# Pool engine ordering between the split group-norm writes and the corner gathers, in a two-layer deformable convolution kernel

A Trainium2 kernel in raw Bass, reviewed for correctness before it was run.

## The reference

~~~python
import numpy as np
import jax
import jax.numpy as jnp
def _softmax(x, axis=-1):
    return jax.nn.softmax(x, axis=axis)
def _gelu(x):
    return jax.nn.gelu(x, approximate=True)
def _silu(x):
    return jax.nn.silu(x)
def _sigmoid(x):
    return jax.nn.sigmoid(x)
def _layernorm(x, axis=-1, eps=1e-05):
    m = jnp.mean(x, axis=axis, keepdims=True)
    v = jnp.var(x, axis=axis, keepdims=True)
    return (x - m) / jnp.sqrt(v + eps)
def _scatter_add(tgt, idx, src, axis=0):
    return tgt.at[idx].add(src)
def _segment_sum(src, seg, n):
    return jax.ops.segment_sum(src, seg, n)
kernel_name = 'mk_conv_preact_d2_conv_nchw128_r4_fb5ca2'
def setup_inputs(seed: int=0):
    np.random.seed(seed)
    _w = jnp.asarray
    def _rec_inputs():
        import jax
        import jax.numpy as jnp
        _gk = jax.random.key(seed)
        x = -0.0003929 + 0.9999 * jax.random.normal(jax.random.fold_in(_gk, 1), (2, 32, 64, 64), jnp.float32)
        return x
    x = _rec_inputs()
    def _L0_conv_setup():
        import jax, jax.numpy as jnp
        import numpy as np
        B, D, H, W, K = (2, 32, 64, 64, 4)
        OFFSET_SCALE = 1.0
        BN_EPS = 1e-05
        def conv2d(x, w, b=None, pad='SAME'):
            y = jax.lax.conv_general_dilated(x, w, (1, 1), pad, dimension_numbers=('NCHW', 'OIHW', 'NCHW'))
            if b is not None:
                y = y + b[None, :, None, None]
            return y
        def grid_sample_border(img, gx, gy):
            b, d, h, w = img.shape
            x = jnp.clip((gx + 1.0) * 0.5 * (w - 1), 0.0, w - 1)
            y = jnp.clip((gy + 1.0) * 0.5 * (h - 1), 0.0, h - 1)
            x0f = jnp.floor(x)
            y0f = jnp.floor(y)
            wx = x - x0f
            wy = y - y0f
            x0 = x0f.astype(jnp.int32)
            y0 = y0f.astype(jnp.int32)
            x1 = jnp.minimum(x0 + 1, w - 1)
            y1 = jnp.minimum(y0 + 1, h - 1)
            imgT = jnp.transpose(img, (0, 2, 3, 1))
            bidx = jnp.arange(b)[:, None, None, None]
            def gather(yi, xi):
                return imgT[bidx, yi, xi]
            out = gather(y0, x0) * ((1 - wx) * (1 - wy))[..., None] + gather(y0, x1) * (wx * (1 - wy))[..., None] + gather(y1, x0) * ((1 - wx) * wy)[..., None] + gather(y1, x1) * (wx * wy)[..., None]
            return out
        key = jax.random.key(seed)
        ks = jax.random.split(key, 6)
        return {'bev': jax.random.normal(ks[0], (B, D, H, W), jnp.float32), 'offset_w': jax.random.normal(ks[1], (2 * K, D, 3, 3), jnp.float32) * 0.02, 'offset_b': jax.random.normal(ks[2], (2 * K,), jnp.float32) * 0.02, 'weight_w': jax.random.normal(ks[3], (K, D, 3, 3), jnp.float32) * 0.05, 'weight_b': jnp.zeros((K,), jnp.float32), 'proj_w': jax.random.normal(ks[4], (D, D, 1, 1), jnp.float32) * (1.0 / np.sqrt(D)), 'bn_gamma': jnp.ones((D,), jnp.float32), 'bn_beta': jnp.zeros((D,), jnp.float32)}
    _L0_conv_all = _L0_conv_setup()
    _L0_conv_in = {k: v for k, v in _L0_conv_all.items() if k in ('offset_w', 'offset_b', 'weight_w', 'weight_b', 'proj_w', 'bn_gamma', 'bn_beta')}
    del _L0_conv_all
    def _L1_conv_setup():
        import jax, jax.numpy as jnp
        import numpy as np
        KS = 3
        N = KS * KS
        PAD = 1
        def _conv2d(x, w, b=None, stride=1, padding=0):
            out = jax.lax.conv_general_dilated(x, w, (stride, stride), [(padding, padding), (padding, padding)], dimension_numbers=('NCHW', 'OIHW', 'NCHW'))
            if b is not None:
                out = out + b[None, :, None, None]
            return out
        key = jax.random.key(seed)
        ks = jax.random.split(key, 4)
        c_i, c_o, B, H, W = (32, 32, 2, 32, 32)
        s = 1.0 / np.sqrt(c_i * KS * KS)
        return {'x': jax.random.normal(ks[0], (B, c_i, H, W), jnp.float32), 'w_p': jax.random.normal(ks[1], (2 * N, c_i, KS, KS), jnp.float32) * s, 'b_p': jnp.zeros((2 * N,), jnp.float32), 'w_m': jax.random.normal(ks[2], (N, c_i, KS, KS), jnp.float32) * s, 'b_m': jnp.zeros((N,), jnp.float32), 'w_conv': jax.random.normal(ks[3], (c_o, c_i, KS, KS), jnp.float32) * s}
    _L1_conv_all = _L1_conv_setup()
    _L1_conv_in = {k: v for k, v in _L1_conv_all.items() if k in ('w_p', 'b_p', 'w_m', 'b_m', 'w_conv')}
    del _L1_conv_all
    return {'x': x, 'L0_conv_offset_w': _L0_conv_in['offset_w'], 'L0_conv_offset_b': _L0_conv_in['offset_b'], 'L0_conv_weight_w': _L0_conv_in['weight_w'], 'L0_conv_weight_b': _L0_conv_in['weight_b'], 'L0_conv_proj_w': _L0_conv_in['proj_w'], 'L0_conv_bn_gamma': _L0_conv_in['bn_gamma'], 'L0_conv_bn_beta': _L0_conv_in['bn_beta'], 'L1_conv_w_p': _L1_conv_in['w_p'], 'L1_conv_b_p': _L1_conv_in['b_p'], 'L1_conv_w_m': _L1_conv_in['w_m'], 'L1_conv_b_m': _L1_conv_in['b_m'], 'L1_conv_w_conv': _L1_conv_in['w_conv']}
def reference(x, L0_conv_offset_w, L0_conv_offset_b, L0_conv_weight_w, L0_conv_weight_b, L0_conv_proj_w, L0_conv_bn_gamma, L0_conv_bn_beta, L1_conv_w_p, L1_conv_b_p, L1_conv_w_m, L1_conv_b_m, L1_conv_w_conv):
    import jax
    import jax.numpy as jnp
    def _L0_conv_ref(bev, offset_w, offset_b, weight_w, weight_b, proj_w, bn_gamma, bn_beta):
        import jax, jax.numpy as jnp
        import numpy as np
        B, D, H, W, K = (2, 32, 64, 64, 4)
        OFFSET_SCALE = 1.0
        BN_EPS = 1e-05
        def conv2d(x, w, b=None, pad='SAME'):
            y = jax.lax.conv_general_dilated(x, w, (1, 1), pad, dimension_numbers=('NCHW', 'OIHW', 'NCHW'))
            if b is not None:
                y = y + b[None, :, None, None]
            return y
        def grid_sample_border(img, gx, gy):
            b, d, h, w = img.shape
            x = jnp.clip((gx + 1.0) * 0.5 * (w - 1), 0.0, w - 1)
            y = jnp.clip((gy + 1.0) * 0.5 * (h - 1), 0.0, h - 1)
            x0f = jnp.floor(x)
            y0f = jnp.floor(y)
            wx = x - x0f
            wy = y - y0f
            x0 = x0f.astype(jnp.int32)
            y0 = y0f.astype(jnp.int32)
            x1 = jnp.minimum(x0 + 1, w - 1)
            y1 = jnp.minimum(y0 + 1, h - 1)
            imgT = jnp.transpose(img, (0, 2, 3, 1))
            bidx = jnp.arange(b)[:, None, None, None]
            def gather(yi, xi):
                return imgT[bidx, yi, xi]
            out = gather(y0, x0) * ((1 - wx) * (1 - wy))[..., None] + gather(y0, x1) * (wx * (1 - wy))[..., None] + gather(y1, x0) * ((1 - wx) * wy)[..., None] + gather(y1, x1) * (wx * wy)[..., None]
            return out
        b, d, h, w = bev.shape
        offsets = conv2d(bev, offset_w, offset_b) * OFFSET_SCALE
        w_logits = conv2d(bev, weight_w, weight_b)
        attn = jax.nn.softmax(w_logits, axis=1)
        xs = jnp.linspace(-1.0, 1.0, w)
        ys = jnp.linspace(-1.0, 1.0, h)
        base_x = xs[:, None] * jnp.ones((1, h), jnp.float32)
        base_y = jnp.ones((w, 1), jnp.float32) * ys[None, :]
        off = offsets.reshape(b, K, 2, h, w)
        dx = off[:, :, 0]
        dy = off[:, :, 1]
        dx_n = dx * (2.0 / (w - 1)) if w > 1 else dx * 0.0
        dy_n = dy * (2.0 / (h - 1)) if h > 1 else dy * 0.0
        gx = base_x[None, None] + dx_n
        gy = base_y[None, None] + dy_n
        sampled = grid_sample_border(bev, gx, gy)
        aggregated = jnp.einsum('bkhwd,bkhw->bdhw', sampled, attn)
        y = conv2d(aggregated, proj_w)
        mean = jnp.mean(y, axis=(0, 2, 3), keepdims=True)
        var = jnp.mean((y - mean) ** 2, axis=(0, 2, 3), keepdims=True)
        y = (y - mean) * jax.lax.rsqrt(var + BN_EPS)
        y = y * bn_gamma[None, :, None, None] + bn_beta[None, :, None, None]
        return jax.nn.gelu(y, approximate=False)
    def _L1_conv_ref(x, w_p, b_p, w_m, b_m, w_conv):
        import jax, jax.numpy as jnp
        import numpy as np
        KS = 3
        N = KS * KS
        PAD = 1
        def _conv2d(x, w, b=None, stride=1, padding=0):
            out = jax.lax.conv_general_dilated(x, w, (stride, stride), [(padding, padding), (padding, padding)], dimension_numbers=('NCHW', 'OIHW', 'NCHW'))
            if b is not None:
                out = out + b[None, :, None, None]
            return out
        b, c, h, w = x.shape
        offset = _conv2d(x, w_p, b_p, padding=1)
        m = jax.nn.sigmoid(_conv2d(x, w_m, b_m, padding=1))
        xp = jnp.pad(x, ((0, 0), (0, 0), (PAD, PAD), (PAD, PAD)))
        Hp, Wp = (h + 2 * PAD, w + 2 * PAD)
        r = np.arange(-(KS - 1) // 2, (KS - 1) // 2 + 1)
        pnx, pny = np.meshgrid(r, r, indexing='ij')
        p_n = jnp.asarray(np.concatenate([pnx.ravel(), pny.ravel()]), jnp.float32)
        p0x = np.tile(np.arange(1, h + 1)[:, None], (1, w))
        p0y = np.tile(np.arange(1, w + 1)[None, :], (h, 1))
        p_0 = jnp.asarray(np.concatenate([np.tile(p0x[None], (N, 1, 1)), np.tile(p0y[None], (N, 1, 1))], 0), jnp.float32)
        p = offset + p_0[None] + p_n[None, :, None, None]
        p = jnp.transpose(p, (0, 2, 3, 1))
        px, py = (p[..., :N], p[..., N:])
        fx = jnp.floor(jax.lax.stop_gradient(px))
        fy = jnp.floor(jax.lax.stop_gradient(py))
        q_lt_x = jnp.clip(fx, 0, Hp - 1).astype(jnp.int32)
        q_lt_y = jnp.clip(fy, 0, Wp - 1).astype(jnp.int32)
        q_rb_x = jnp.clip(fx + 1, 0, Hp - 1).astype(jnp.int32)
        q_rb_y = jnp.clip(fy + 1, 0, Wp - 1).astype(jnp.int32)
        px = jnp.clip(px, 0, Hp - 1)
        py = jnp.clip(py, 0, Wp - 1)
        g_lt = (1 + (q_lt_x - px)) * (1 + (q_lt_y - py))
        g_rb = (1 - (q_rb_x - px)) * (1 - (q_rb_y - py))
        g_lb = (1 + (q_lt_x - px)) * (1 - (q_rb_y - py))
        g_rt = (1 - (q_rb_x - px)) * (1 + (q_lt_y - py))
        x_flat = xp.reshape(b, c, Hp * Wp)
        def gather(qx, qy):
            idx = (qx * Wp + qy).reshape(b, 1, h * w * N)
            return jnp.take_along_axis(x_flat, idx, axis=2).reshape(b, c, h, w, N)
        x_off = g_lt[:, None] * gather(q_lt_x, q_lt_y) + g_rb[:, None] * gather(q_rb_x, q_rb_y) + g_lb[:, None] * gather(q_lt_x, q_rb_y) + g_rt[:, None] * gather(q_rb_x, q_lt_y)
        x_off = x_off * jnp.transpose(m, (0, 2, 3, 1))[:, None]
        x_off = x_off.reshape(b, c, h, w, KS, KS).transpose(0, 1, 2, 4, 3, 5)
        x_off = x_off.reshape(b, c, h * KS, w * KS)
        return _conv2d(x_off, w_conv, None, stride=KS, padding=0)
    def _gn(v, G=32, eps=1e-05):
        B_, C_, H_, W_ = v.shape
        g = v.reshape(B_, G, C_ // G, H_, W_)
        m = jnp.mean(g, axis=(2, 3, 4), keepdims=True)
        s = jnp.var(g, axis=(2, 3, 4), keepdims=True)
        return ((g - m) / jnp.sqrt(s + eps)).reshape(v.shape)
    def _ln_c(v, eps=1e-06):
        m = jnp.mean(v, axis=1, keepdims=True)
        s = jnp.var(v, axis=1, keepdims=True)
        return (v - m) / jnp.sqrt(s + eps)
    def _ln_t(v, eps=1e-05):
        m = jnp.mean(v, axis=-1, keepdims=True)
        s = jnp.var(v, axis=-1, keepdims=True)
        return (v - m) / jnp.sqrt(s + eps)
    def _to_tokens(v):
        B_, C_, H_, W_ = v.shape
        return v.reshape(B_, C_, H_ * W_).transpose(0, 2, 1)
    def _from_tokens(t, like):
        B_, C_, H_, W_ = like.shape
        return t.transpose(0, 2, 1).reshape(B_, C_, H_, W_)
    x = x + _L0_conv_ref(_gn(x), L0_conv_offset_w, L0_conv_offset_b, L0_conv_weight_w, L0_conv_weight_b, L0_conv_proj_w, L0_conv_bn_gamma, L0_conv_bn_beta)
    x = x + _L1_conv_ref(_gn(x), L1_conv_w_p, L1_conv_b_p, L1_conv_w_m, L1_conv_b_m, L1_conv_w_conv)
    return x
_drawn_inputs = setup_inputs
def setup_inputs(seed=0):
    import zlib
    import numpy as np
    out = dict(_drawn_inputs(seed))
    spreads = {'L0_conv_weight_b': (0.0, 0.8),
     'L0_conv_bn_gamma': (1.0, 0.2),
     'L0_conv_bn_beta': (0.0, 0.1),
     'L1_conv_b_p': (0.0, 0.1),
     'L1_conv_b_m': (0.0, 0.8)}
    factors = {'L0_conv_offset_b': 3.072}
    for name, (base, spread) in spreads.items():
        noise = np.random.default_rng([zlib.crc32(name.encode()), seed]).standard_normal(out[name].shape)
        drawn = base * np.exp(spread * noise) if base else spread * noise
        out[name] = jnp.asarray(drawn.astype(out[name].dtype))
    for name, factor in factors.items():
        out[name] = (out[name] * factor).astype(out[name].dtype)
    return out
~~~

## The kernel before

This version failed with a data race:

~~~text
RaceCondition: Serialization hazard (Pool instruction with Q7 core 0 reading SBUF partitions 32-47 then Pool instruction with Q7 core 2 reading SBUF partitions 32-47): the earlier instruction is Pool instruction #9 and engine Pool is only synchronized with Pool instructions through #8 when the current instruction issues; two Q7 cores both reading, or both writing, the same 16 SBUF partitions at the same time can corrupt data and hang the Pool engine (seen on trn2 hardware). Make the Pool engine wait for the earlier instruction's completion before it issues the current one.
Earlier instruction:
I-199 :  PL TensorScalarPtr wait:S[affine]>=2 out=[dt.float32@xn_set+283206:[[8712, 32], [66, 64], [1, 64]]] in=[dt.float32@raw_set+266240:[[8192, 32], [1, 4096]], dt.float32@aff_set+194:[[6, 32], [1, 1]], dt.float32@aff_set+195:[[6, 32], [1, 1]]] op0=AluOpType.mult reverse0=False op1=AluOpType.add reverse1=False apply_transpose=False is_tensor_scalar_addr=False is_scalar_tensor_tensor=False is_tensor_tensor_scan=False negate_second_output=False  update:S[norm_pool]++1
Current instruction:
I-220 :  PL DMACopy out=[dt.float32@got0_set:[[1152, 128], [1, 128]]] in=[dt.float32@table0_set:[[128, 8704], [1, 128]], dt.uint32@idx_set:[[72, 128], [1, 1]], R[Pool_last_index_218]] queue=qPoolDynamic mode=Copy oob_is_err=True cce_op=AluOpType.bypass single_packet=False ant_dge_precooked=False  update:S[arrived00]+=16
~~~

~~~python
from contextlib import ExitStack
import concourse.bass as bass
from concourse import mybir
ALU = mybir.AluOpType
ACT = mybir.ActivationFunctionType
F32 = mybir.dt.float32
I32 = mybir.dt.int32
U32 = mybir.dt.uint32
AX_X = mybir.AxisListType.X
P = 128
B, C, H, W = 2, 32, 64, 64
HW = H * W
CORNERS = P // C
WP = W + 2
FLAT = (H + 2) * WP
TT = 4
GPIX = TT * P
GROWS = GPIX // W
GB = HW // GPIX
NG = B * GB
TAB = 34 * P
NCHUNK = -(-TAB // GPIX)
S_OF = (4, 9)
HI_OF = (W - 1, W + 1)
GN_EPS = 1e-5
BN_EPS = 1e-5
def chunk_tiles(c):
    return min(TT, TAB // P - c * TT)
def sent(slot, n):
    return (n + 1 - slot) // 2
def build(nc, x, conv_w0, conv_w1, bias0, bias1, grid0, grid1, rows, corner_base, proj_bd, w4, gamma, beta,
          ident, corner_fold, out):
    with ExitStack() as ctx:
        def sb(name, shape, dt=F32):
            return ctx.enter_context(nc.sbuf_tensor(name, shape, dt))
        def psum(name, shape):
            return ctx.enter_context(nc.psum_tensor(name, shape, F32))
        def sem(name):
            return ctx.enter_context(nc.semaphore(name))
        table = [nc.dram_tensor(f"table{l}", [B * TAB, P], F32, kind="Internal").ap() for l in range(2)]
        raw = sb("raw", [P, B, HW])
        xn = sb("xn", [P, B, FLAT])
        y0 = sb("y0", [P, NG, GPIX])
        wconv = [sb(f"wconv{l}", [P, 4, 3 * S_OF[l]]) for l in range(2)]
        bias = [sb(f"bias{l}", [3 * S_OF[l], 1]) for l in range(2)]
        conv_out = sb("conv_out", [3 * 9, GPIX])
        grid = [sb(f"grid{l}", [P, 3 * S_OF[l]]) for l in range(2)]
        rowpos = sb("rowpos", [P, NG * TT])
        tbase = sb("tbase", [P, 2, NG])
        pbd = sb("pbd", [P, P])
        w4sb = sb("w4sb", [P, 9, C])
        gam = sb("gam", [P, 1])
        bet = sb("bet", [P, 1])
        idn = sb("idn", [P, P])
        stats = sb("stats", [P, NG, 6])
        mv = sb("mv", [P, 3, 2])
        std = sb("std", [P, 3])
        aff = sb("aff", [P, 3, 2])
        trow = sb("trow", [P, 2, TT, P])
        coord = sb("coord", [P, 2, TT * 3 * 9])
        pos = sb("pos", [P, 2 * TT * 9])
        rnd = sb("rnd", [P, 2 * TT * 9], I32)
        over = sb("over", [P, 2 * TT * 9])
        flo = sb("flo", [P, 2 * TT * 9])
        frac = sb("frac", [P, 2 * TT * 9 * 2])
        rowidx = sb("rowidx", [P, TT * 9])
        idx = sb("idx", [P, 2, TT * 9], U32)
        wgt = sb("wgt", [P, 2, TT * 9 * 4])
        soft = sb("soft", [P, 3, TT])
        shifted = sb("shifted", [P, 2, TT * 4])
        mod = sb("mod", [P, 2, TT * 9])
        modn = sb("modn", [P, TT * 9])
        got = [sb(f"got{t}", [P, 9 * P]) for t in range(TT)]
        prod = sb("prod", [P, 2, 9 * P])
        ysum = sb("ysum", [P, 2, P])
        ysumT = sb("ysumT", [P, GPIX])
        fold = sb("fold", [P, P])
        sampT = sb("sampT", [P, 9, GPIX])
        fin = sb("fin", [C, 2, GPIX])
        ps_tab = [psum(f"ps_tab{k}", [P, GPIX]) for k in range(2)]
        ps_raw = psum("ps_raw", [3 * 9, GPIX])
        ps_conv = psum("ps_conv", [P, 2, TT, 3 * 9])
        ps_x = [psum(f"ps_x{k}", [P, GPIX]) for k in range(3)]
        ps_o = psum("ps_o", [P, GPIX])
        x_in = [sem(f"x_in{b}") for b in range(B)]
        const_in = sem("const_in")
        pads_zero = sem("pads_zero")
        dve_step = sem("dve_step")
        slot_taken = sem("slot_taken")
        bias_full = sem("bias_full")
        gn_var = sem("gn_var")
        gn_std = sem("gn_std")
        affine = sem("affine")
        norm_act = sem("norm_act")
        norm_dve = sem("norm_dve")
        norm_pool = sem("norm_pool")
        tab_mm = sem("tab_mm")
        tab_copied = sem("tab_copied")
        slot_out = [sem(f"slot_out{k}") for k in range(2)]
        conv_raw = sem("conv_raw")
        conv_sb = sem("conv_sb")
        conv_mm = sem("conv_mm")
        conv_read = sem("conv_read")
        logit = sem("logit")
        gate = sem("gate")
        index = sem("index")
        arrived = [[sem(f"arrived{l}{t}") for t in range(TT)] for l in range(2)]
        used = sem("used")
        summed = sem("summed")
        y_mm = sem("y_mm")
        y_turned = sem("y_turned")
        ysumT_copied = sem("ysumT_copied")
        y_copied = sem("y_copied")
        y_stats = sem("y_stats")
        gelu = sem("gelu")
        x1 = sem("x1")
        trans = sem("trans")
        trans_copied = sem("trans_copied")
        out_mm = sem("out_mm")
        out_copied = sem("out_copied")
        stored = [sem(f"stored{k}") for k in range(2)]
        block = ctx.enter_context(nc.Block())
        NCONST = 16
        def shifted_view(b, g):
            dy, dx = g // 2, g % 2
            v = xn[C * g:C * (g + 1), b, :].rearrange("p (r c) -> p r c", c=WP)
            return v[:, 1 - dy:1 - dy + H, 1 - dx:1 - dx + W]
        def raw_view(b, g):
            return raw[C * g:C * (g + 1), b, :].rearrange("p (r c) -> p r c", c=W)
        @block.sync
        def _(sp):
            for b in range(B):
                for g in range(CORNERS):
                    sp.dma_start(raw[C * g:C * (g + 1), b, :],
                                 x[b].rearrange("c h w -> c (h w)")).then_inc(x_in[b], 16)
            n = 0
            for l in range(2):
                for b in range(B):
                    for c in range(NCHUNK):
                        nt = chunk_tiles(c)
                        sp.wait_ge(tab_copied, n + 1)
                        r0 = b * TAB + c * GPIX
                        sp.dma_start(table[l][r0:r0 + nt * P, :].rearrange("(t p) w -> p t w", p=P),
                                     trow[:, n % 2, 0:nt, :]).then_inc(slot_out[n % 2], 16)
                        n += 1
            for b in range(B):
                with sp.Fori(0, GB // 2) as i:
                    for u in range(2):
                        sp.wait_ge(out_copied, b * GB + 2 * i + u + 1)
                        sp.dma_start(out[b].rearrange("c h w -> c (h w)")[:, bass.ds((2 * i + u) * GPIX, GPIX)],
                                     fin[:, u, :]).then_inc(stored[u], 16)
            for u in range(2):
                sp.wait_ge(stored[u], 16 * NG // 2)
        @block.gpsimd
        def _(pool):
            step = [0]
            def normalise(b, k):
                pool.wait_ge(affine, k)
                for g in (1,):
                    nc.gpsimd.tensor_scalar(shifted_view(b, g), raw_view(b, g), aff[C * g:C * (g + 1), b, 0:1],
                                            aff[C * g:C * (g + 1), b, 1:2], ALU.mult,
                                            ALU.add).then_inc(norm_pool, 1)
            nc.gpsimd.memset(xn[:, 0, :], 0.0).then_inc(pads_zero, 1)
            nc.gpsimd.memset(xn[:, 1, :], 0.0).then_inc(pads_zero, 1)
            for l in range(2):
                S = S_OF[l]
                for b in range(B):
                    pool.wait_ge(pads_zero, 2)
                    normalise(b, 3 * l + b + 1)
                for b in range(B):
                    for k in range(2):
                        pool.wait_ge(slot_out[k], 16 * sent(k, (l * B + b + 1) * NCHUNK))
                    with pool.Fori(0, GB // 2) as i:
                        for u in range(2):
                            g = b * GB + 2 * i + u
                            pool.wait_ge(index, l * NG + g + 1)
                            for t in range(TT):
                                pool.wait_ge(used, (l * NG + g) * TT + t + 1)
                                pool.sem_inc(slot_taken, 1)
                                for s in range(S):
                                    k = t * S + s
                                    pool.indirect_dma_start(
                                        got[t][:, s * P:(s + 1) * P], None, table[l],
                                        bass.IndirectOffsetOnAxis(ap=idx[:, u, k:k + 1], axis=0),
                                    ).then_inc(arrived[l][t], 16)
        @block.scalar
        def _(act):
            for dst, src in ([(wconv[0][:], conv_w0), (wconv[1][:], conv_w1), (pbd[:], proj_bd), (idn[:], ident), (fold[:], corner_fold),
                              (bias[0][:], bias0), (bias[1][:], bias1),
                              (grid[0][:], grid0), (grid[1][:], grid1), (rowpos[:], rows),
                              (tbase[:], corner_base), (w4sb[:], w4)]):
                act.dma_start(dst, src).then_inc(const_in, 16)
            for g in range(2):
                act.dma_start(gam[64 * g:64 * (g + 1), :], gamma).then_inc(const_in, 16)
                act.dma_start(bet[64 * g:64 * (g + 1), :], beta).then_inc(const_in, 16)
            def root(n, col):
                act.wait_ge(gn_var, n)
                nc.scalar.activation(std[:, col:col + 1], mv[:, col, 1:2], ACT.Sqrt).then_inc(gn_std, 1)
            def normalise(b, k):
                act.wait_ge(pads_zero, 2)
                act.wait_ge(affine, k)
                for g in (0, 2):
                    nc.scalar.activation(shifted_view(b, g), raw_view(b, g), ACT.Identity,
                                         bias=aff[C * g:C * (g + 1), b, 1:2],
                                         scale=aff[C * g:C * (g + 1), b, 0:1]).then_inc(norm_act, 1)
            def copy_table(l, b):
                for c in range(NCHUNK):
                    n = (l * B + b) * NCHUNK + c
                    nt = chunk_tiles(c)
                    act.wait_ge(tab_mm, n + 1)
                    if n >= 2:
                        act.wait_ge(slot_out[n % 2], 16 * sent(n % 2, n))
                    nc.scalar.activation(trow[:, n % 2, 0:nt, :],
                                         ps_tab[n % 2][:, 0:nt * P].rearrange("p (t w) -> p t w", w=P),
                                         ACT.Copy).then_inc(tab_copied, 1)
            def copy_conv(l, g):
                N = 3 * S_OF[l]
                act.wait_ge(conv_raw, l * NG + g + 1)
                if not (isinstance(g, int) and l * NG + g == 0):
                    act.wait_ge(conv_mm, l * NG + g)
                nc.scalar.activation(conv_out[0:N, :], ps_raw[0:N, :], ACT.Identity,
                                     bias=bias[l][:, 0:1]).then_inc(conv_sb, 1)
            act.wait_ge(const_in, 16 * NCONST)
            root(1, 0)
            root(2, 1)
            normalise(0, 1)
            normalise(1, 2)
            copy_table(0, 0)
            def exps(g, u):
                act.wait_ge(logit, g + 1)
                nc.scalar.activation(mod[:, u, 0:TT * 4], shifted[:, u, :], ACT.Exp).then_inc(gate, 1)
            for g in range(2):
                copy_conv(0, g)
                exps(g, g)
            copy_table(0, 1)
            def copy_y(g):
                act.wait_ge(y_turned, TT * (g + 1))
                nc.scalar.activation(ysumT[:], ps_x[0][:, :], ACT.Copy).then_inc(ysumT_copied, 1)
                act.wait_ge(y_mm, g + 1)
                nc.scalar.activation(y0[:, bass.ds(g, 1), :].rearrange("p a n -> p (a n)"), ps_x[2][:, :],
                                     ACT.Copy).then_inc(y_copied, 1)
            with act.Fori(0, NG // 2 - 1) as i:
                for u in range(2):
                    copy_conv(0, 2 * i + u + 2)
                    copy_y(2 * i + u)
                    exps(2 * i + u + 2, u)
            copy_y(NG - 2)
            copy_y(NG - 1)
            root(3, 2)
            act.wait_ge(affine, 3)
            for g in range(NG):
                nc.scalar.activation(y0[:, g, :], y0[:, g, :], ACT.Gelu, bias=aff[:, 2, 1:2],
                                     scale=aff[:, 2, 0:1]).then_inc(gelu, 1)
            root(4, 0)
            root(5, 1)
            normalise(0, 4)
            normalise(1, 5)
            copy_table(1, 0)
            def sigmoids(g, u):
                act.wait_ge(logit, NG + g + 1)
                nc.scalar.activation(mod[:, u, :].rearrange("p (t s) -> p t s", s=9),
                                     coord[:, u, :].rearrange("p (t n) -> p t n", n=27)[:, :, 18:27],
                                     ACT.Sigmoid).then_inc(gate, 1)
            def copy_samples(g, u):
                for t in range(TT):
                    for j in range(3):
                        act.wait_ge(trans, (g * TT + t) * 3 + j + 1)
                        nc.scalar.activation(sampT[:, 3 * j:3 * j + 3, t * P:(t + 1) * P],
                                             ps_x[j][:, 0:3 * P].rearrange("p (k n) -> p k n", k=3),
                                             ACT.Copy).then_inc(trans_copied, 1)
            def copy_out(g, u, free):
                act.wait_ge(out_mm, g + 1)
                if free is not None:
                    act.wait_ge(stored[u], free)
                nc.scalar.activation(fin[:, u, :], ps_o[0:C, :], ACT.Copy).then_inc(out_copied, 1)
            for g in range(2):
                copy_conv(1, g)
                sigmoids(g, g)
            copy_table(1, 1)
            for u in range(2):
                copy_conv(1, u + 2)
                copy_samples(u, u)
                sigmoids(u + 2, u)
                copy_out(u, u, None)
            with act.Fori(1, NG // 2 - 1) as i:
                for u in range(2):
                    copy_conv(1, 2 * i + u + 2)
                    copy_samples(2 * i + u, u)
                    sigmoids(2 * i + u + 2, u)
                    copy_out(2 * i + u, u, i * 16)
            for u in range(2):
                copy_samples(NG - 2 + u, u)
                copy_out(NG - 2 + u, u, 16 * (NG // 2 - 1))
        @block.tensor
        def _(pe):
            def normalised(l, b):
                pe.wait_ge(norm_act, 2 * (l * B + b + 1))
                pe.wait_ge(norm_dve, l * B + b + 1)
                pe.wait_ge(norm_pool, l * B + b + 1)
            def make_table(l, b):
                normalised(l, b)
                for c in range(NCHUNK):
                    n = (l * B + b) * NCHUNK + c
                    if n >= 2:
                        pe.wait_ge(tab_copied, n - 1)
                    for t in range(chunk_tiles(c)):
                        dst = ps_tab[n % 2][:, t * P:(t + 1) * P]
                        src = xn[:, b, (c * TT + t) * P:(c * TT + t + 1) * P]
                        if l == 0:
                            last = nc.tensor.matmul(dst, src, pbd[:], start=True, stop=True)
                        else:
                            last = nc.tensor.transpose(dst, src, idn[:])
                    last.then_inc(tab_mm, 1)
            def convolve(l, g):
                b, r = g // GB, (g % GB) * GROWS
                if g % GB < 2:
                    normalised(l, b)
                n = l * NG + g
                if n >= 1:
                    pe.wait_ge(conv_sb, n)
                v = xn[:, b, :].rearrange("p (r c) -> p r c", c=WP)
                for k in range(4):
                    ty, tx = 2 * (k // 2), 2 * (k % 2)
                    last = nc.tensor.matmul(ps_raw[0:3 * S_OF[l], :], wconv[l][:, k, :],
                                            v[:, r + ty:r + ty + GROWS, tx:tx + W], start=(k == 0), stop=(k == 3))
                last.then_inc(conv_raw, 1)
            def turn_conv(l, g):
                N = 3 * S_OF[l]
                n = l * NG + g
                pe.wait_ge(conv_sb, n + 1)
                if n >= 2:
                    pe.wait_ge(conv_read, n - 1)
                for t in range(TT):
                    last = nc.tensor.transpose(ps_conv[:, g % 2, t, 0:N], conv_out[0:N, t * P:(t + 1) * P],
                                               idn[0:N, 0:N])
                last.then_inc(conv_mm, 1)
            def turn_y(g):
                if g >= 1:
                    pe.wait_ge(ysumT_copied, g)
                for t in range(TT):
                    pe.wait_ge(summed, g * TT + t + 1)
                    nc.tensor.transpose(ps_x[0][:, t * P:(t + 1) * P], ysum[:, t % 2, :], idn[:]).then_inc(y_turned, 1)
            def fold_y(g):
                pe.wait_ge(ysumT_copied, g + 1)
                if g >= 1:
                    pe.wait_ge(y_stats, g)
                    pe.wait_ge(y_copied, g)
                nc.tensor.matmul(ps_x[2][:, :], fold[:], ysumT[:], start=True, stop=True).then_inc(y_mm, 1)
            def deform(g):
                for t in range(TT):
                    pe.wait_ge(used, (NG + g) * TT + t + TT + 1)
                    for j in range(3):
                        n = (g * TT + t) * 3 + j
                        if n >= 3:
                            pe.wait_ge(trans_copied, n - 2)
                        for k in range(3):
                            s = 3 * j + k
                            last = nc.tensor.transpose(ps_x[j][:, k * P:(k + 1) * P],
                                                       prod[:, t % 2, s * P:(s + 1) * P], idn[:])
                        last.then_inc(trans, 1)
            def convolve_samples(g):
                pe.wait_ge(trans_copied, 3 * TT * (g + 1))
                if g >= 1:
                    pe.wait_ge(out_copied, g)
                b, r = g // GB, g % GB
                for s in range(9):
                    nc.tensor.matmul(ps_o[0:C, :], w4sb[:, s, :], sampT[:, s, :], start=(s == 0), stop=False)
                nc.tensor.matmul(ps_o[0:C, :], idn[0:C, 0:C], raw[0:C, b, r * GPIX:(r + 1) * GPIX],
                                 start=False, stop=True).then_inc(out_mm, 1)
            pe.wait_ge(const_in, 16 * NCONST)
            for l in range(2):
                make_table(l, 0)
                for g in range(2):
                    convolve(l, g)
                    turn_conv(l, g)
                make_table(l, 1)
                for g in range(NG):
                    if g + 2 < NG:
                        convolve(l, g + 2)
                    if l == 0:
                        turn_y(g)
                    else:
                        deform(g)
                    if g + 2 < NG:
                        turn_conv(l, g + 2)
                    if l == 0:
                        fold_y(g)
                    else:
                        convolve_samples(g)
        @block.vector
        def _(dve):
            at = [0]
            lap = [0]
            def link(ins):
                ins.then_inc(dve_step, 1)
                at[0] += 1
                dve.wait_ge(dve_step, lap[0] + at[0])
            def loop(start, end, steps, body):
                first = at[0]
                with dve.Fori(start, end) as i:
                    lap[0] = (i - start) * steps
                    body(i)
                    assert at[0] == first + steps, at[0] - first
                lap[0] = 0
                at[0] = first + (end - start) * steps
            def finish_affine(n, col):
                dve.wait_ge(gn_std, n)
                link(nc.vector.reciprocal(aff[:, col, 0:1], std[:, col:col + 1]))
                if col == 2:
                    link(nc.vector.tensor_tensor(aff[:, 2, 0:1], aff[:, 2, 0:1], gam[:], ALU.mult))
                link(nc.vector.tensor_tensor(aff[:, col, 1:2], mv[:, col, 0:1], aff[:, col, 0:1], ALU.mult))
                if col == 2:
                    nc.vector.tensor_tensor(aff[:, 2, 1:2], bet[:], aff[:, 2, 1:2], ALU.subtract).then_inc(affine, 1)
                else:
                    nc.vector.tensor_scalar(aff[:, col, 1:2], aff[:, col, 1:2], -1.0, None,
                                            ALU.mult).then_inc(affine, 1)
            def aggregate(col):
                a, z = (0, NG) if col == 2 else (col * GB, (col + 1) * GB)
                link(nc.vector.bn_aggr(mv[:, col, :], stats[:, a:z, :]))
                nc.vector.tensor_scalar(mv[:, col, 1:2], mv[:, col, 1:2], BN_EPS if col == 2 else GN_EPS,
                                        None, ALU.add).then_inc(gn_var, 1)
            def normalise(b, k):
                dve.wait_ge(affine, k)
                g = 3
                nc.vector.tensor_scalar(shifted_view(b, g), raw_view(b, g), aff[C * g:C * (g + 1), b, 0:1],
                                        aff[C * g:C * (g + 1), b, 1:2], ALU.mult, ALU.add).then_inc(norm_dve, 1)
            def places(l, g, u):
                S = S_OF[l]
                N = TT * S
                n = l * NG + g
                co = coord[:, u, 0:3 * N].rearrange("p (t n) -> p t n", n=3 * S)
                by_s = lambda ap: ap.rearrange("p (r t s) -> p r t s", r=2, t=TT)
                dve.wait_ge(conv_mm, n + 1)
                nc.vector.tensor_tensor(co, ps_conv[:, u, :, 0:3 * S],
                                        grid[l][:].unsqueeze(1).broadcast_to([P, TT, 3 * S]),
                                        ALU.add).then_inc(conv_read, 1)
                dve.wait_ge(conv_read, n + 1)
                part = co[:, :, S:2 * S] if l == 0 else co[:, :, 0:S]
                link(nc.vector.tensor_tensor(part, part,
                                             rowpos[:, bass.ds(g * TT, TT)].unsqueeze(2).broadcast_to([P, TT, S]),
                                             ALU.add))
                if l == 0:
                    link(nc.vector.tensor_reduce(soft[:, 0, :], co[:, :, 2 * S:3 * S], AX_X, ALU.max))
                    nc.vector.tensor_tensor(shifted[:, u, :].rearrange("p (t s) -> p t s", s=S),
                                            co[:, :, 2 * S:3 * S],
                                            soft[:, 0, :].unsqueeze(2).broadcast_to([P, TT, S]),
                                            ALU.subtract).then_inc(logit, 1)
                else:
                    nc.vector.memset(soft[:, 0, :], 0.0).then_inc(logit, 1)
                hi = float(HI_OF[l])
                link(nc.vector.tensor_scalar(by_s(pos[:, 0:2 * N]),
                                             co[:, :, 0:2 * S].rearrange("p t (r s) -> p r t s", r=2),
                                             0.0, hi, ALU.max, ALU.min))
                link(nc.vector.tensor_scalar(rnd[:, 0:2 * N], pos[:, 0:2 * N], hi - 1.0, None, ALU.min))
                link(nc.vector.tensor_tensor(over[:, 0:2 * N], rnd[:, 0:2 * N], pos[:, 0:2 * N], ALU.is_gt))
                link(nc.vector.tensor_tensor(flo[:, 0:2 * N], rnd[:, 0:2 * N], over[:, 0:2 * N], ALU.subtract))
                link(nc.vector.tensor_scalar(rowidx[:, 0:N], flo[:, 0:N], float(WP), tbase[:, l, bass.ds(g, 1)],
                                             ALU.mult, ALU.add))
                nc.vector.tensor_tensor(idx[:, u, 0:N], rowidx[:, 0:N], flo[:, N:2 * N], ALU.add).then_inc(index, 1)
                fr = frac[:, 0:4 * N].rearrange("p (n w) -> p n w", w=2)
                link(nc.vector.tensor_tensor(fr[:, :, 1], pos[:, 0:2 * N], flo[:, 0:2 * N], ALU.subtract))
                link(nc.vector.tensor_scalar(fr[:, :, 0], fr[:, :, 1], -1.0, 1.0, ALU.mult, ALU.add))
                dve.wait_ge(gate, n + 1)
                m = mod[:, u, 0:N]
                if l == 0:
                    link(nc.vector.tensor_reduce(soft[:, 1, :], m.rearrange("p (t s) -> p t s", s=S), AX_X, ALU.add))
                    link(nc.vector.reciprocal(soft[:, 2, :], soft[:, 1, :]))
                    link(nc.vector.tensor_tensor(modn[:, 0:N].rearrange("p (t s) -> p t s", s=S),
                                                 m.rearrange("p (t s) -> p t s", s=S),
                                                 soft[:, 2, :].unsqueeze(2).broadcast_to([P, TT, S]), ALU.mult))
                    m = modn[:, 0:N]
                link(nc.vector.tensor_tensor(fr[:, 0:N, :], fr[:, 0:N, :], m.unsqueeze(2).broadcast_to([P, N, 2]),
                                             ALU.mult))
                link(nc.vector.tensor_tensor(wgt[:, u, 0:4 * N].rearrange("p (n y x) -> p n y x", y=2, x=2),
                                             fr[:, 0:N, :].unsqueeze(3).broadcast_to([P, N, 2, 2]),
                                             fr[:, N:2 * N, :].unsqueeze(2).broadcast_to([P, N, 2, 2]), ALU.mult))
            def weigh(l, g, t, u, prods_free):
                S = S_OF[l]
                dve.wait_ge(arrived[l][t], 16 * S * (g + 1))
                if prods_free is not None:
                    prods_free()
                nc.vector.tensor_tensor(
                    prod[:, t % 2, 0:S * P].rearrange("p (n c) -> p n c", c=C),
                    got[t][:, 0:S * P].rearrange("p (n c) -> p n c", c=C),
                    wgt[:, u, 4 * S * t:4 * S * (t + 1)].unsqueeze(2).broadcast_to([P, 4 * S, C]), ALU.mult).then_inc(used, 1)
            def sum_samples(g, u, first):
                for t in range(TT):
                    weigh(0, g, t, u, None)
                    dve.wait_ge(used, TT + g * TT + t + 1)
                    if not (first and t < 2):
                        dve.wait_ge(y_turned, g * TT + t - 1)
                    nc.vector.tensor_reduce(ysum[:, t % 2, :],
                                            prod[:, t % 2, 0:4 * P].rearrange("p (s n) -> p n s", n=P),
                                            AX_X, ALU.add).then_inc(summed, 1)
            def y_statistics(g):
                dve.wait_ge(y_mm, g + 1)
                nc.vector.bn_stats(stats[:, bass.ds(g, 1), :].rearrange("p a n -> p (a n)"),
                                   ps_x[2][:, :]).then_inc(y_stats, 1)
            nc.vector.memset(soft[:, 0, :], 0.0).then_inc(used, TT)
            dve.wait_ge(const_in, 16 * NCONST)
            for b in range(B):
                dve.wait_ge(x_in[b], 16 * CORNERS)
                for k in range(GB):
                    last = nc.vector.bn_stats(stats[:, b * GB + k, :], raw[:, b, k * GPIX:(k + 1) * GPIX])
                link(last)
                aggregate(b)
                finish_affine(b + 1, b)
                dve.wait_ge(pads_zero, 2)
                normalise(b, b + 1)
            places(0, 0, 0)
            places(0, 1, 1)
            for u in range(2):
                sum_samples(u, u, u == 0)
                places(0, u + 2, u)
                y_statistics(u)
            def turn0(i):
                for u in range(2):
                    sum_samples(2 * i + u, u, False)
                    places(0, 2 * i + u + 2, u)
                    y_statistics(2 * i + u)
            loop(1, NG // 2 - 1, 2 * 14, turn0)
            for u in range(2):
                sum_samples(NG - 2 + u, u, False)
                y_statistics(NG - 2 + u)
            dve.wait_ge(y_stats, NG)
            aggregate(2)
            finish_affine(3, 2)
            for b in range(B):
                for k in range(GB):
                    g = b * GB + k
                    dve.wait_ge(gelu, g + 1)
                    view = raw[:, b, k * GPIX:(k + 1) * GPIX]
                    link(nc.vector.tensor_tensor(view, view, y0[:, g, :], ALU.add))
                    last = nc.vector.bn_stats(stats[:, g, :], view)
                link(last)
                aggregate(b)
            for b in range(B):
                finish_affine(4 + b, b)
                normalise(b, 4 + b)
            places(1, 0, 0)
            places(1, 1, 1)
            def apply_weights(g, u, first):
                for t in range(TT):
                    free = None if first and t < 2 else (lambda: dve.wait_ge(trans, (g * TT + t - 1) * 3))
                    weigh(1, g, t, u, free)
            for u in range(2):
                apply_weights(u, u, u == 0)
                places(1, u + 2, u)
            def turn(i):
                for u in range(2):
                    apply_weights(2 * i + u, u, False)
                    places(1, 2 * i + u + 2, u)
            loop(1, NG // 2 - 1, 2 * 10, turn)
            for u in range(2):
                apply_weights(NG - 2 + u, u, False)
_OUT = ((B, C, H, W), 'float32')
def _lay_out(inputs):
    import numpy as np
    f = {k: np.asarray(v) for k, v in inputs.items()}
    def taps(w):
        n = w.shape[0]
        full = np.zeros((n, C, 4, 4), w.dtype)
        full[:, :, :3, :3] = w
        v = full.reshape(n, C, 2, 2, 2, 2)
        return np.ascontiguousarray(v.transpose(3, 5, 1, 2, 4, 0).reshape(P, 4, n))
    ow, ob = f["L0_conv_offset_w"], f["L0_conv_offset_b"]
    conv_w0 = np.concatenate([ow[1::2], ow[0::2], f["L0_conv_weight_w"]], 0)
    bias0 = np.concatenate([ob[1::2], ob[0::2], f["L0_conv_weight_b"]])[:, None]
    conv_w1 = np.concatenate([f["L1_conv_w_p"], f["L1_conv_w_m"]], 0)
    bias1 = np.concatenate([f["L1_conv_b_p"], f["L1_conv_b_m"]])[:, None]
    proj = f["L0_conv_proj_w"][:, :, 0, 0]
    proj_bd = np.zeros((P, P), proj.dtype)
    for g in range(CORNERS):
        proj_bd[g * C:(g + 1) * C, g * C:(g + 1) * C] = proj.T
    wc = f["L1_conv_w_conv"].reshape(C, C, 9).transpose(1, 2, 0)
    w4 = np.concatenate([wc] * CORNERS, 0)
    p = np.arange(P)
    col = (p % W).astype(np.float32)[:, None]
    grid0 = np.zeros((P, 12), np.float32)
    grid0[:, 0:4] = col
    k = np.arange(9)
    grid1 = np.zeros((P, 27), np.float32)
    grid1[:, 0:9] = (k // 3)[None, :]
    grid1[:, 9:18] = col + (k % 3)[None, :]
    t = np.arange(NG * TT)
    rows = (2 * (t % (HW // P))[None, :] + (p // W)[:, None]).astype(np.float32)
    img = (np.arange(NG) // GB) * TAB
    base = np.broadcast_to(np.stack([img + WP + 1, img])[None], (P, 2, NG)).astype(np.float32)
    twice = lambda v: np.ascontiguousarray(np.concatenate([v, v])[:, None])
    named = dict(x=f["x"], conv_w0=taps(conv_w0), conv_w1=taps(conv_w1), bias0=bias0, bias1=bias1, grid0=grid0,
                 grid1=grid1, rows=rows, corner_base=base, proj_bd=proj_bd, w4=w4,
                 gamma=twice(f["L0_conv_bn_gamma"]), beta=twice(f["L0_conv_bn_beta"]),
                 ident=np.eye(P, dtype=np.float32),
                 corner_fold=np.kron(np.ones((CORNERS, CORNERS)), np.eye(C)).astype(np.float32))
    return {k: np.ascontiguousarray(v) for k, v in named.items()}
def kernel(**inputs):
    import numpy as _np
    import concourse.bacc as _bacc
    from concourse import mybir as _mybir
    from concourse.bass_utils import run_bass_kernel_spmd as _run
    nc = _bacc.Bacc("TRN2", target_bir_lowering=False, num_devices=1)
    arrays, args = {}, []
    for name, a in _lay_out(inputs).items():
        arrays[f"in_{name}"] = a
        args.append(nc.dram_tensor(f"in_{name}", a.shape, _mybir.dt.from_np(a.dtype), kind="ExternalInput").ap())
    shape, dtype = _OUT
    args.append(nc.dram_tensor("out_0", shape, _mybir.dt.from_np(_np.dtype(dtype)), kind="ExternalOutput").ap())
    build(nc, *args)
    r = _run(nc, [arrays], core_ids=[0])
    return r.results[0]["out_0"]
~~~

## The change

The kernel normalises each image into four shifted copies, with Scalar, Vector and Pool each taking some channel groups. It builds a four-corner table in DRAM, and Pool then gathers sampled rows from that table by indirect DMA. The change makes Pool wait for its own normalisation instructions of the layer before it issues any gather. The gather's reads by Q7 core 2 therefore no longer overlap the reads that core 0 makes in the normalisation.

~~~diff
--- before.py
+++ after.py
@@ -166,8 +166,9 @@
                 S = S_OF[l]
                 for b in range(B):
                     pool.wait_ge(pads_zero, 2)
                     normalise(b, 3 * l + b + 1)
+                pool.wait_ge(norm_pool, B * (l + 1))
                 for b in range(B):
                     for k in range(2):
                         pool.wait_ge(slot_out[k], 16 * sent(k, (l * B + b + 1) * NCHUNK))
                     with pool.Fori(0, GB // 2) as i:
~~~

## The check

The check is the build for the chip, then a run in the instruction-level simulator with its race detector on. The run must end, and the outputs must be finite and agree with the reference within bounds. The ways it can end:

A. it passes
B. a data race: two accesses to the same memory (SBUF, PSUM or DRAM) that nothing orders, a PSUM bank conflict among them
C. a semaphore race: a wait that different increments can meet, or an increment or clear that is not ordered with a wait and can change what the wait sees
D. deadlock or hang: instructions wait on each other for ever, whether the build finds the cycle, the simulator stops, or the run times out
E. NaN or inf turns up in an output or on the way
F. wrong values: finite, but they differ from the reference by more than the check allows
G. a read of memory that was never written or still holds another tile's data, or an access out of bounds
H. the build refuses the kernel: no space, an operand or instruction that the hardware rules do not allow, or a check of the builder such as low-precision accumulation
I. the chip stops the program with an error

## The review, before the run

**The changed wait.** `normalise` on Pool covers only `for g in (1,)` and adds one to `norm_pool` per image. The totals are 2 after layer 0 and 4 after layer 1, and `pool.wait_ge(norm_pool, B * (l + 1))` asks for 2 and 4. Pool is the only incrementer, and the named earlier instruction (image 1, `update:S[norm_pool]++1`) supplies the second count. No engine must act between it and the wait, so the wait cannot deadlock.

**The opposite hazard, layer 0 gathers then layer 1 normalise.** Pool waits for `affine` 4. Vector raises it only after every `dve.wait_ge(arrived[l][t], 16 * S * (g + 1))` of layer 0. All descriptor reads of `idx` are then complete. The two memsets are covered by `pads_zero` 2.

**xn, raw, aff rewritten for layer 1.** The layer 0 readers reach Vector through `norm_*`, PE, `conv_mm` and `arrived`. The new writers wait for `affine` 4 and 5. PE waits on all three `norm` semaphores with counts 2, 1 and 1 per image. Safe.

**Gather buffers.** `used` starts at 4. Gather n of tile t waits for 4n+t+1, which is the weigh of n-1. `idx[:, u]` is rewritten only after group g has fully arrived. Safe.

**Table.** NCHUNK is 9. Image 0 needs 5 stores on slot 0 and 4 on slot 1, as `sent` gives, with one store in flight per slot. The largest row is 62·66+62+67 = 4221 in layer 0 and 64·66+64 = 4288 in layer 1, both under 4352. Image 0 gathers can overlap image 1 stores. The rows are disjoint, but the gather's printed pattern spans all 8704 rows, so a checker that uses the pattern instead of the indices would object.

**Vector step counts.** `places` makes 14 links in layer 0 and 10 in layer 1, matching `2 * 14` and `2 * 10`. `loop` asserts this.

**ps_conv, two halves in one bank.** `conv_read` alone protects only the half. `turn_conv(g+2)` also follows `turn_y(g)` or `deform(g)`, whose waits come after `places(g+1)` on Vector. For g = 1, Scalar's `copy_conv` follows `exps(0)` or `sigmoids(0)`, so the read of half 0 is finished. Safe.

**prod, ysum, ysumT, sampT, fin.** The waits `y_turned` m-1, `trans` 3(m-1), `out_mm` and `stored` i·16 each match the previous user. The last `copy_y` is ordered before Gelu through `gn_std` 3 and `affine` 3.

**ps_x[2], the least trusted place.** Scalar's `copy_y` and Vector's `y_statistics` both read this bank after `y_mm`. For g up to 13, Vector first passes `places(g+2)`, which waits for the `gate` that Scalar raises after `copy_y(g)`. The reads are therefore ordered.

For g = 14 and 15 there is no `places`, and nothing orders the two reads. The Trainium skill's page "PSUM — Partial Sum Buffer" counts Scalar and Vector reads of one bank and quadrant as a collision. The data cannot change in the simulator, because `fold_y` waits for both `y_stats` and `y_copied`. Whether the detector reports a read against a read is the open question. This code sits outside the change, and the earlier run stopped before reaching it. The tuned state of the kernel suggests that this tail has run before.

**Progress.** In layer 0, `copy_y(g)` precedes `exps(g+2)` on Scalar, and `turn_conv(g+2)` precedes `fold_y(g)` on PE. In layer 1, `sigmoids(g+2)` needs `turn_conv(g+2)`. No cycle was found.

**Numerics and layout.** The floor is right whether int conversion rounds or truncates. Row and column swap in layer 0 matches the reference's `base_x`. Zero pads make the doubled border weights of layer 1 harmless. The residual comes in through `idn[0:C, 0:C]`. PSUM takes eight banks.

A 0.62, B 0.28, C 0.02, D 0.02, E 0.01, F 0.02, G 0.01, H 0.01, I 0.01
Forecast: A

## The result

The version failed with a data race.

~~~text
PsumBankConflict: PSUM bank conflict (core 0): Activation READ(ps_x2) and the earlier DVE READ(ps_x2) both use PSUM bank 6, partitions 0-31, and nothing orders them: the earlier instruction is DVE instruction #436 and engine Activation is only synchronized with DVE instructions through #435. Two engines may not access one 2048-byte PSUM bank within the same 32-partition quadrant at the same time, reads included and whether or not their bytes overlap (here partitions 0-127 on DVE and 0-127 on Activation): the bank is one single-ported RAM per partition and the hardware does not arbitrate. On trn2 the NEFF runs to completion and NRT reports TRAINIUM_NC_ERROR_TYPE_PSUM_COLLISION (NRT_EXEC_COMPLETED_WITH_ERR, code 1004), a colliding read can return corrupted data and a colliding Activation or DVE write is mostly dropped; measured for every pairing of a PE write, an Activation read or write and a DVE read or write in one block, clean across quadrants and across banks. Order the two with a semaphore wait, or put them on different banks. (neuron-cc's scheduler fences such pairs, in a pass concourse does not run; Tile serializes the accesses to each PSUM bank.)
Prior Instruction I-3860 : DVE BNStats wait:S[y_mm]>=15 out=[dt.float32@stats_set+84:[[96, 128], [1, 6]]] in=[dt.float32@ps_x2_set:[[512, 128], [1, 512]]]  update:S[y_stats]++1
Current Instruction I-1196 : ACT Activation wait:S[y_mm]>=15 out=[dt.float32@y0_set+7168:[[8192, 128], [1, 512]]] in=[dt.float32@ps_x2_set:[[512, 128], [1, 512]], 0, 1, 0] func=ActivationFunctionType.Copy  update:S[y_copied]++1
~~~

## The repair

A later version passed the same check. Against the failing version:

~~~diff
--- before.py
+++ after.py
@@ -22,13 +22,14 @@
 NCHUNK = -(-TAB // GPIX)
 S_OF = (4, 9)
 HI_OF = (W - 1, W + 1)
+BASE_OF = (WP + 1, 0)
 GN_EPS = 1e-5
 BN_EPS = 1e-5
 def chunk_tiles(c):
     return min(TT, TAB // P - c * TT)
 def sent(slot, n):
     return (n + 1 - slot) // 2
-def build(nc, x, conv_w0, conv_w1, bias0, bias1, grid0, grid1, rows, corner_base, proj_bd, w4, gamma, beta,
+def build(nc, x, conv_w0, conv_w1, bias0, bias1, grid0, grid1, rows, proj_bd, w4, gamma, beta,
           ident, corner_fold, out):
     with ExitStack() as ctx:
         def sb(name, shape, dt=F32):
@@ -37,7 +38,8 @@
             return ctx.enter_context(nc.psum_tensor(name, shape, F32))
         def sem(name):
             return ctx.enter_context(nc.semaphore(name))
-        table = [nc.dram_tensor(f"table{l}", [B * TAB, P], F32, kind="Internal").ap() for l in range(2)]
+        table = [[nc.dram_tensor(f"table{l}{b}", [TAB, P], F32, kind="Internal").ap() for b in range(B)]
+                 for l in range(2)]
         raw = sb("raw", [P, B, HW])
         xn = sb("xn", [P, B, FLAT])
         y0 = sb("y0", [P, NG, GPIX])
@@ -46,7 +48,6 @@
         conv_out = sb("conv_out", [3 * 9, GPIX])
         grid = [sb(f"grid{l}", [P, 3 * S_OF[l]]) for l in range(2)]
         rowpos = sb("rowpos", [P, NG * TT])
-        tbase = sb("tbase", [P, 2, NG])
         pbd = sb("pbd", [P, P])
         w4sb = sb("w4sb", [P, 9, C])
         gam = sb("gam", [P, 1])
@@ -120,7 +121,7 @@
         out_copied = sem("out_copied")
         stored = [sem(f"stored{k}") for k in range(2)]
         block = ctx.enter_context(nc.Block())
-        NCONST = 16
+        NCONST = 15
         def shifted_view(b, g):
             dy, dx = g // 2, g % 2
             v = xn[C * g:C * (g + 1), b, :].rearrange("p (r c) -> p r c", c=WP)
@@ -139,8 +140,8 @@
                     for c in range(NCHUNK):
                         nt = chunk_tiles(c)
                         sp.wait_ge(tab_copied, n + 1)
-                        r0 = b * TAB + c * GPIX
-                        sp.dma_start(table[l][r0:r0 + nt * P, :].rearrange("(t p) w -> p t w", p=P),
+                        r0 = c * GPIX
+                        sp.dma_start(table[l][b][r0:r0 + nt * P, :].rearrange("(t p) w -> p t w", p=P),
                                      trow[:, n % 2, 0:nt, :]).then_inc(slot_out[n % 2], 16)
                         n += 1
             for b in range(B):
@@ -181,7 +182,7 @@
                                 for s in range(S):
                                     k = t * S + s
                                     pool.indirect_dma_start(
-                                        got[t][:, s * P:(s + 1) * P], None, table[l],
+                                        got[t][:, s * P:(s + 1) * P], None, table[l][b],
                                         bass.IndirectOffsetOnAxis(ap=idx[:, u, k:k + 1], axis=0),
                                     ).then_inc(arrived[l][t], 16)
         @block.scalar
@@ -189,7 +190,7 @@
             for dst, src in ([(wconv[0][:], conv_w0), (wconv[1][:], conv_w1), (pbd[:], proj_bd), (idn[:], ident), (fold[:], corner_fold),
                               (bias[0][:], bias0), (bias[1][:], bias1),
                               (grid[0][:], grid0), (grid[1][:], grid1), (rowpos[:], rows),
-                              (tbase[:], corner_base), (w4sb[:], w4)]):
+                              (w4sb[:], w4)]):
                 act.dma_start(dst, src).then_inc(const_in, 16)
             for g in range(2):
                 act.dma_start(gam[64 * g:64 * (g + 1), :], gamma).then_inc(const_in, 16)
@@ -329,8 +330,8 @@
                 N = 3 * S_OF[l]
                 n = l * NG + g
                 pe.wait_ge(conv_sb, n + 1)
-                if n >= 2:
-                    pe.wait_ge(conv_read, n - 1)
+                if n >= 1:
+                    pe.wait_ge(conv_read, n)
                 for t in range(TT):
                     last = nc.tensor.transpose(ps_conv[:, g % 2, t, 0:N], conv_out[0:N, t * P:(t + 1) * P],
                                                idn[0:N, 0:N])
@@ -344,7 +345,6 @@
             def fold_y(g):
                 pe.wait_ge(ysumT_copied, g + 1)
                 if g >= 1:
-                    pe.wait_ge(y_stats, g)
                     pe.wait_ge(y_copied, g)
                 nc.tensor.matmul(ps_x[2][:, :], fold[:], ysumT[:], start=True, stop=True).then_inc(y_mm, 1)
             def deform(g):
@@ -455,7 +455,7 @@
                 link(nc.vector.tensor_scalar(rnd[:, 0:2 * N], pos[:, 0:2 * N], hi - 1.0, None, ALU.min))
                 link(nc.vector.tensor_tensor(over[:, 0:2 * N], rnd[:, 0:2 * N], pos[:, 0:2 * N], ALU.is_gt))
                 link(nc.vector.tensor_tensor(flo[:, 0:2 * N], rnd[:, 0:2 * N], over[:, 0:2 * N], ALU.subtract))
-                link(nc.vector.tensor_scalar(rowidx[:, 0:N], flo[:, 0:N], float(WP), tbase[:, l, bass.ds(g, 1)],
+                link(nc.vector.tensor_scalar(rowidx[:, 0:N], flo[:, 0:N], float(WP), float(BASE_OF[l]),
                                              ALU.mult, ALU.add))
                 nc.vector.tensor_tensor(idx[:, u, 0:N], rowidx[:, 0:N], flo[:, N:2 * N], ALU.add).then_inc(index, 1)
                 fr = frac[:, 0:4 * N].rearrange("p (n w) -> p n w", w=2)
@@ -494,9 +494,9 @@
                                             prod[:, t % 2, 0:4 * P].rearrange("p (s n) -> p n s", n=P),
                                             AX_X, ALU.add).then_inc(summed, 1)
             def y_statistics(g):
-                dve.wait_ge(y_mm, g + 1)
+                dve.wait_ge(y_copied, g + 1)
                 nc.vector.bn_stats(stats[:, bass.ds(g, 1), :].rearrange("p a n -> p (a n)"),
-                                   ps_x[2][:, :]).then_inc(y_stats, 1)
+                                   y0[:, bass.ds(g, 1), :].rearrange("p a n -> p (a n)")).then_inc(y_stats, 1)
             nc.vector.memset(soft[:, 0, :], 0.0).then_inc(used, TT)
             dve.wait_ge(const_in, 16 * NCONST)
             for b in range(B):
@@ -585,11 +585,9 @@
     grid1[:, 9:18] = col + (k % 3)[None, :]
     t = np.arange(NG * TT)
     rows = (2 * (t % (HW // P))[None, :] + (p // W)[:, None]).astype(np.float32)
-    img = (np.arange(NG) // GB) * TAB
-    base = np.broadcast_to(np.stack([img + WP + 1, img])[None], (P, 2, NG)).astype(np.float32)
     twice = lambda v: np.ascontiguousarray(np.concatenate([v, v])[:, None])
     named = dict(x=f["x"], conv_w0=taps(conv_w0), conv_w1=taps(conv_w1), bias0=bias0, bias1=bias1, grid0=grid0,
-                 grid1=grid1, rows=rows, corner_base=base, proj_bd=proj_bd, w4=w4,
+                 grid1=grid1, rows=rows, proj_bd=proj_bd, w4=w4,
                  gamma=twice(f["L0_conv_bn_gamma"]), beta=twice(f["L0_conv_bn_beta"]),
                  ident=np.eye(P, dtype=np.float32),
                  corner_fold=np.kron(np.ones((CORNERS, CORNERS)), np.eye(C)).astype(np.float32))
~~~

## Which parts matter

Each of these was run through the same check:

- only the part of the repair at lines 123 to 143 (from `NCONST = 16`) of the failing version: was refused by the build ("IndexError: too many indices for AP: access pattern is 1-dimensional, but 2 were indexed /   line 609, in kernel: build(nc, *args) /   line 130, in build: @block.sync")
- only the part of the repair at lines 184 to 192 (from `got[t][:, s * P:(s + 1) * P], None, table[l],`) of the failing version: was refused by the build ("  line 609, in kernel: build(nc, *args) /   line 154, in build: @block.gpsimd /   line 183, in _: pool.indirect_dma_start(")
- only the part of the repair at lines 332 to 347 (from `if n >= 2:`) of the failing version: failed with a data race, as before
- the repair without its part at lines 40 to 49 (from `table = [nc.dram_tensor(f"table{l}", [B * TAB, P], F32, kind="Internal`) of the failing version: was refused by the build ("IndexError: too many indices for AP: access pattern is 1-dimensional, but 2 were indexed /   line 607, in kernel: build(nc, *args) /   line 131, in build: @block.sync")
- the repair without its part at lines 332 to 347 (from `if n >= 2:`) of the failing version: passed the check

## Why

**The fault.** In layer 0, `fold_y(g)` writes `ps_x[2]` and raises `y_mm`. Two engines then read that bank on the same signal. Scalar's `copy_y` does `act.wait_ge(y_mm, g + 1)` and copies `ps_x[2]` into `y0`. Vector's `y_statistics` does `dve.wait_ge(y_mm, g + 1)` and runs `bn_stats` on `ps_x[2][:, :]`. Neither waits for the other.

For groups 0 to 13 an indirect chain orders them. Vector runs `places(0, g + 2, ...)` before `y_statistics(g)`. `places` waits for `gate` at g + 3, which Scalar raises in `exps(g + 2, u)` after `copy_y(g)`. So Scalar's read is finished before Vector's begins.

The last two groups have no `places`. Vector runs `sum_samples(NG - 2 + u, u, False)` and then `y_statistics(NG - 2 + u)` directly. Scalar runs `copy_y(NG - 2)` and `copy_y(NG - 1)` with no `exps`.

**The message.** `y0_set+7168` is 14·512 and `stats_set+84` is 14·6, so both instructions belong to group 14 = NG − 2. Both carry `wait:S[y_mm]>=15`. In Vector's code, the instruction before this BNStats is the last `tensor_reduce` of `sum_samples(14)`. Scalar knows of it through `summed`, PE's transposes and `y_turned` at 60. That fits "only synchronized with DVE instructions through #435", with the BNStats as #436. Group 15 has the same shape; the report stops at 14.

**The changed line.** `pool.wait_ge(norm_pool, B * (l + 1))` did its job in layer 0. The Pool report did not return, and the run reached group 14. The conflict lies in code that the change did not touch.

**What the repair does.** The cure is in `y_statistics`. It now waits for `y_copied` at g + 1 and reads `y0[:, bass.ds(g, 1), :]` in SBUF. Vector no longer touches bank 6 in layer 0, so no pair of readers is left there. This removes the collision and does not merely silence the check. `y_copied` also orders Scalar's write of `y0` before Vector's read.

Two edits share the part at lines 332 to 347. One drops `pe.wait_ge(y_stats, g)` from `fold_y`, a wait that has no use once Vector no longer reads the bank. The other tightens the wait on `conv_read` in `turn_conv` from n − 1 to n. That part alone failed as before, and the repair without it passed. So this part neither cures the failure nor is needed for the pass.

The remaining edits split the table per image, drop `tbase` and use `BASE_OF`. They do not touch `ps_x[2]`. The runs of their pieces that are shown were refused by the build, because the pieces depend on one another, so those runs say nothing about the conflict.

**Not settled.** The `y_statistics` edit alone is not run. The smallest change the evidence points to is that edit. Changing only its wait to `y_copied`, while still reading `ps_x[2]`, should also order the two reads; this is not run either.

Whether the single table would draw a later report is also open. Group 14's gathers wait for image 1's table stores, so any layer 0 overlap of image 0's gathers with those stores was already past without a report. Layer 1 was not reached in the failing run.

## On a chip

Yes, if the two reads overlap in time, which is likely because both engines are released by the same `y_mm` count. The Trainium skill's page "PSUM — Partial Sum Buffer" gives measurements of a ScalarE read against a VectorE read on one bank and quadrant: the error was raised on 20 of 20 executes (status 1004) and colliding readers mostly got wrong data. Here that could corrupt `y0` or the batch-norm statistics.

## The review in hindsight

The review found the fault and forecast A. It named `ps_x[2]` as least trusted, showed that `gate` orders groups up to 13, and wrote: "For g = 14 and 15 there is no `places`, and nothing orders the two reads." It also cited the rule that makes this a collision.

The step that went wrong is the discount that followed. "Whether the detector reports a read against a read is the open question" was left open, although the earlier failure showed that the detector can report a pair of reads, there under a rule for Pool. That message was itself a report of two reads: "two Q7 cores both reading, or both writing, the same 16 SBUF partitions".

"The tuned state of the kernel suggests that this tail has run before" assumed a history that nothing supported. The earlier run stopped at a layer 0 gather into `got0` from `table0`. The review itself says that run stopped before this code.

The remark that the data cannot change is beside the point, since a bank conflict between two reads needs no change of data.

The review was right about `norm_pool` and about `ps_conv`. The tighter `conv_read` wait proved unnecessary.

## What to carry to other kernels

When two engines read one PSUM bank after the same semaphore count, order the reads, or let the second engine wait for the SBUF copy and read that; two reads of one bank in one 32-partition quadrant collide just as a read and a write do. Check the peeled first and last trips separately, because an ordering that comes only through the next group's work disappears where there is no next group. When a change cures one race report, treat all code behind the old stopping point as not yet checked.
